# Relational graph layer with summed edge messages, ReLU, residual and LayerNorm

A Trainium2 kernel in Tile, and a series of changes to it. Each change is traced through the code, then its result is given.

`messages` multiplies each 128-node block by the three weight matrices, splits both message types into three BF16 pieces in `m3`, and writes them to the DRAM `table`, with the self term in `own`. For destination blocks 0 to 29, `place` gives each edge a slot by source block and writes `packed`; `packed_sums` spreads a row of it over all partitions, compares it with `pid1` to get a one-hot, picks messages from `m3` by matmul and sums them by destination in PSUM. Edges beyond 32 slots are gathered into `msg_s`, and blocks 30 to 48 are served by `gathered`, which reads `table` row by row. The parts are Python generators stepped against each other, and the framework derives the waits between engines and DMAs from the order in which instructions are traced. If `matched` differs from the number of edges, `sums_over_all` computes all output rows again from `table` and `own`.

## The reference

~~~python
import numpy as np
import jax
import jax.numpy as jnp
def _softmax(x, axis=-1):
    return jax.nn.softmax(x, axis=axis)
def _gelu(x):
    return jax.nn.gelu(x, approximate=True)
def _silu(x):
    return jax.nn.silu(x)
def _sigmoid(x):
    return jax.nn.sigmoid(x)
def _layernorm(x, axis=-1, eps=1e-05):
    m = jnp.mean(x, axis=axis, keepdims=True)
    v = jnp.var(x, axis=axis, keepdims=True)
    return (x - m) / jnp.sqrt(v + eps)
def _scatter_add(tgt, idx, src, axis=0):
    return tgt.at[idx].add(src)
def _segment_sum(src, seg, n):
    return jax.ops.segment_sum(src, seg, n)
kernel_name = 'mk_gnn_resnorm_d1_gnn_r8_bc10ac'
def setup_inputs(seed: int=0):
    np.random.seed(seed)
    _w = jnp.asarray
    def _rec_inputs():
        import jax
        import jax.numpy as jnp
        _gk = jax.random.key(seed)
        x = -0.0008691 + 1 * jax.random.normal(jax.random.fold_in(_gk, 1), (6250, 128), jnp.float32)
        src = jax.random.randint(jax.random.fold_in(_gk, 2), (100000,), 0, 6250, jnp.int32)
        dst = jax.random.randint(jax.random.fold_in(_gk, 3), (100000,), 0, 6250, jnp.int32)
        _o = jnp.argsort(dst, stable=True)
        src = src[_o]
        dst = dst[_o]
        edge_type_2 = jax.random.randint(jax.random.fold_in(_gk, 12), (100000,), 0, 2, jnp.int32)
        return (x, src, dst, edge_type_2)
    x, src, dst, edge_type_2 = _rec_inputs()
    def _L0_gnn_setup():
        import jax, jax.numpy as jnp
        import numpy as np
        IN_DIM = 128
        OUT_DIM = 128
        N_NODES = 1250
        N_EDGES = 80000
        key = jax.random.key(seed)
        ks = jax.random.split(key, 9)
        X = jax.random.normal(ks[0], (N_NODES, IN_DIM), dtype=jnp.float32)
        edge_index = jax.random.randint(ks[1], (2, N_EDGES), 0, N_NODES, dtype=jnp.int64)
        edge_types = jax.random.randint(ks[2], (N_EDGES,), 0, 2, dtype=jnp.int64)
        s = 1.0 / np.sqrt(IN_DIM)
        W_data = jax.random.uniform(ks[3], (OUT_DIM, IN_DIM), minval=-s, maxval=s, dtype=jnp.float32)
        b_data = jax.random.uniform(ks[4], (OUT_DIM,), minval=-s, maxval=s, dtype=jnp.float32)
        W_control = jax.random.uniform(ks[5], (OUT_DIM, IN_DIM), minval=-s, maxval=s, dtype=jnp.float32)
        b_control = jax.random.uniform(ks[6], (OUT_DIM,), minval=-s, maxval=s, dtype=jnp.float32)
        W_self = jax.random.uniform(ks[7], (OUT_DIM, IN_DIM), minval=-s, maxval=s, dtype=jnp.float32)
        b_self = jax.random.uniform(ks[8], (OUT_DIM,), minval=-s, maxval=s, dtype=jnp.float32)
        return {'X': X, 'edge_index': edge_index, 'edge_types': edge_types, 'W_data': W_data, 'b_data': b_data, 'W_control': W_control, 'b_control': b_control, 'W_self': W_self, 'b_self': b_self}
    _L0_gnn_all = _L0_gnn_setup()
    _L0_gnn_in = {k: v for k, v in _L0_gnn_all.items() if k in ('W_data', 'b_data', 'W_control', 'b_control', 'W_self', 'b_self')}
    del _L0_gnn_all
    return {'x': x, 'src': src, 'dst': dst, 'edge_type_2': edge_type_2, 'L0_gnn_W_data': _L0_gnn_in['W_data'], 'L0_gnn_b_data': _L0_gnn_in['b_data'], 'L0_gnn_W_control': _L0_gnn_in['W_control'], 'L0_gnn_b_control': _L0_gnn_in['b_control'], 'L0_gnn_W_self': _L0_gnn_in['W_self'], 'L0_gnn_b_self': _L0_gnn_in['b_self']}
def reference(x, src, dst, edge_type_2, L0_gnn_W_data, L0_gnn_b_data, L0_gnn_W_control, L0_gnn_b_control, L0_gnn_W_self, L0_gnn_b_self):
    import jax
    import jax.numpy as jnp
    def _L0_gnn_ref(X, edge_index, edge_types, W_data, b_data, W_control, b_control, W_self, b_self):
        import jax, jax.numpy as jnp
        import numpy as np
        IN_DIM = 128
        OUT_DIM = 128
        N_NODES = 1250
        N_EDGES = 80000
        src, dst = (edge_index[0], edge_index[1])
        Xs = X[src]
        m_data = Xs @ W_data.T + b_data
        m_ctrl = Xs @ W_control.T + b_control
        msg = jnp.where((edge_types == 0)[:, None], m_data, m_ctrl)
        agg = jax.ops.segment_sum(msg, dst, num_segments=X.shape[0])
        out = agg + (X @ W_self.T + b_self)
        return jax.nn.relu(out)
    edge_index = jnp.stack([src, dst])
    x = _layernorm(x + _L0_gnn_ref(x, edge_index, edge_type_2, L0_gnn_W_data, L0_gnn_b_data, L0_gnn_W_control, L0_gnn_b_control, L0_gnn_W_self, L0_gnn_b_self), axis=-1)
    return x
~~~

## The kernel

This version passes the check below.

~~~python
from contextlib import ExitStack
import concourse.bass as bass
import concourse.tile as tile
from concourse import mybir
from concourse.bass import ds
from concourse.masks import make_identity
from concourse._compat import with_exitstack
F32 = mybir.dt.float32
BF16 = mybir.dt.bfloat16
I32 = mybir.dt.int32
AF = mybir.ActivationFunctionType
ALU = mybir.AluOpType
AX = mybir.AxisListType
SP = mybir.EngineType.SP
PSUM = bass.MemoryType.PSUM
DRAM = bass.MemoryType.DRAM
P = 128
D = 128
D3 = 3 * D
N = 6250
E = 100000
NB = 49
NP = NB * P
NT = 2 * NB
KT = 18
WIN = KT * P
EC = 125
ER = E // EC
EPS = 1e-05
Q = 5
NPG = 6
NPB = Q * NPG
R = 32
NS = (NT + 3) // 4
CH = 6
MSG_BUFS = 6
SC = 25
LAG = 2
BAD = 1e6
@with_exitstack
def kernel_body(
    ctx: ExitStack,
    tc: tile.TileContext,
    x: bass.AP,
    xt: bass.AP,
    edges: bass.AP,
    w: bass.AP,
    bias: bass.AP,
    out: bass.AP,
):
    nc = tc.nc
    dram = ctx.enter_context(tc.tile_pool(name="dram", bufs=1, space=DRAM))
    const = ctx.enter_context(tc.tile_pool(name="const", bufs=1))
    table = dram.tile([NT * P, D3], BF16, name="table")
    own = dram.tile([NP, D], F32, name="own")
    packed = dram.tile([NPB, NT * R], BF16, name="packed")
    total = const.tile([1, 1], I32, name="total")
    def finish(h, parts, xs, work):
        s = work.tile([P, D], F32, name="s")
        nc.vector.tensor_add(s, parts[0], xs[:, 1, :])
        for part in parts[1:]:
            nc.vector.tensor_add(s, part, s)
        nc.vector.scalar_tensor_tensor(h, s, 0.0, xs[:, 0, :], op0=ALU.max, op1=ALU.add)
    def load_rows(b, work):
        xs = work.tile([P, 2, D], F32, name="xs", bufs=5)
        nc.sync.dma_start(xs[:, 0, :], x[b * P : (b + 1) * P, :])
        nc.sync.dma_start(xs[:, 1, :], own[b * P : (b + 1) * P, :])
        return xs
    def norm_and_store(h, b0, n, work):
        mv = work.tile([P, Q, 2], F32, name="mv")
        for j in range(n):
            st = work.tile([P, 6], F32, name="st")
            nc.vector.bn_stats(st, h[:, j, :])
            nc.vector.bn_aggr(mv[:, j, :], st)
        v = work.tile([P, Q], F32, name="v")
        nc.vector.tensor_scalar_add(v[:, :n], mv[:, :n, 1], EPS)
        s0 = work.tile([P, Q], F32, name="s0")
        nc.scalar.activation(s0[:, :n], v[:, :n], AF.Sqrt)
        r0 = work.tile([P, Q], F32, name="r0")
        nc.vector.reciprocal(r0[:, :n], s0[:, :n])
        q = work.tile([P, Q], F32, name="q")
        nc.vector.tensor_mul(q[:, :n], v[:, :n], r0[:, :n])
        nc.vector.tensor_add(q[:, :n], q[:, :n], s0[:, :n])
        rstd = work.tile([P, Q], F32, name="rstd")
        nc.vector.reciprocal(rstd[:, :n], q[:, :n])
        nc.vector.tensor_scalar_mul(rstd[:, :n], rstd[:, :n], 2.0)
        for j in range(n):
            nc.vector.tensor_scalar(h[:, j, :], h[:, j, :], mv[:, j, 0:1], rstd[:, j : j + 1],
                                    op0=ALU.subtract, op1=ALU.mult)
        n0 = b0 * P
        full = min(n, (N - n0) // P)
        if full:
            nc.sync.dma_start(
                out[n0 : n0 + full * P, :].rearrange("(b p) f -> p b f", p=P), h[:, :full, :]
            )
        if full < n:
            n1 = n0 + full * P
            nc.sync.dma_start(out[n1:N, :], h[: N - n1, full, :])
    with ExitStack() as main:
        sums_over_windows(main, tc, x, xt, edges, w, bias, table, own, packed, total,
                          finish, load_rows, norm_and_store)
    matched = nc.values_load(total[0:1, 0:1])
    with tc.If(matched != E), ExitStack() as rest:
        sums_over_all(rest, tc, edges, table, dram, finish, load_rows, norm_and_store)
def sums_over_windows(ctx, tc, x, xt, edges, w, bias, table, own, packed, total,
                      finish, load_rows, norm_and_store):
    nc = tc.nc
    V, A, G, T = nc.vector, nc.scalar, nc.gpsimd, nc.tensor
    const = ctx.enter_context(tc.tile_pool(name="consts", bufs=1))
    work = ctx.enter_context(tc.tile_pool(name="work", bufs=2))
    ps_g = ctx.enter_context(tc.tile_pool(name="ps_g", bufs=3, space=PSUM))
    ps_a = ctx.enter_context(tc.tile_pool(name="ps_a", bufs=1, space=PSUM))
    ctx.enter_context(tc.manual_schedule())
    r0 = const.tile([EC, 1], I32, name="r0")
    nc.sync.dma_start(r0, edges.rearrange("(p k) c -> p (k c)", p=EC)[:, 1:2])
    w_sb = const.tile([D, D3], F32, name="w_sb")
    A.dma_start(w_sb, w)
    b3 = const.tile([3, D3], F32, name="b3")
    A.dma_start(b3, bias.to_broadcast([3, D3]))
    iota_f = const.tile([P, 640], F32, name="iota_f")
    G.iota(iota_f, pattern=[[1, 640]], base=0, channel_multiplier=0,
           allow_small_or_imprecise_dtypes=True)
    pid = const.tile([P, 1], F32, name="pid")
    G.iota(pid, pattern=[[0, 1]], base=0, channel_multiplier=1,
           allow_small_or_imprecise_dtypes=True)
    bound_p = const.tile([NB, 1], F32, name="bound_p")
    V.tensor_scalar_mul(bound_p, pid[:NB], float(P))
    bound_f = const.tile([EC, NB], F32, name="bound_f")
    V.tensor_scalar_mul(bound_f, iota_f[:EC, :NB], float(P))
    pid1 = const.tile([P, 1], F32, name="pid1")
    V.tensor_scalar_add(pid1, pid, 1.0)
    iota_b = const.tile([P, P], BF16, name="iota_b")
    V.tensor_copy(iota_b, iota_f[:, :P])
    iota1_b = const.tile([P, P], BF16, name="iota1_b")
    V.tensor_scalar_add(iota1_b, iota_f[:, :P], 1.0)
    slot_f = const.tile([P, R], F32, name="slot_f")
    V.tensor_scalar_add(slot_f, iota_f[:, :R], 256.0)
    ones = const.tile([P, P], F32, name="ones")
    V.memset(ones, 1.0)
    ones_b = const.tile([P, P], BF16, name="ones_b")
    V.memset(ones_b, 1.0)
    ident = const.tile([P, P], F32, name="ident")
    V.tensor_scalar(ident, iota_f[:, :P], pid, None, op0=ALU.is_equal)
    tri = const.tile([P, P], BF16, name="tri")
    rest = const.tile([P, P], BF16, name="rest")
    tri_f = work.tile([P, P], F32, name="tri_f")
    V.tensor_scalar(tri_f, iota_f[:, :P], pid, None, op0=ALU.is_gt)
    V.scalar_tensor_tensor(tri_f, ident, 256.0, tri_f, op0=ALU.mult, op1=ALU.add)
    V.tensor_copy(tri, tri_f)
    V.tensor_scalar(rest, tri_f, -1.0, 1.0, op0=ALU.mult, op1=ALU.add)
    sel = const.tile([P, 4, NS], BF16, name="sel")
    for t in range(4):
        V.tensor_scalar(sel[:, t, :], iota_f[:, t : t + 4 * NS : 4], pid, None, op0=ALU.is_equal)
    base = const.tile([P, NB], I32, name="base")
    G.iota(base, pattern=[[P, NB]], base=0, channel_multiplier=0)
    fifth = const.tile([P, 2, Q], F32, name="fifth")
    for i in range(2):
        V.tensor_scalar_add(fifth[:, i, :], iota_f[:, :Q], 1.0)
    r0f = work.tile([EC, 1], F32, name="r0f")
    V.tensor_copy(r0f, r0)
    begun = work.tile([EC, NB], F32, name="begun")
    V.tensor_scalar(begun, bound_f, r0f, None, op0=ALU.is_gt)
    row_ps = ps_a.tile([P, 512], F32, name="small")
    T.matmul(row_ps[:NB, 0:1], begun, ones[:EC, 0:1], start=True, stop=True)
    row_f = work.tile([NB, 1], F32, name="row_f")
    V.tensor_scalar(row_f, row_ps[:NB, 0:1], -1.0, 0.0, op0=ALU.add, op1=ALU.max)
    row_i = work.tile([NB, 1], I32, name="row_i")
    V.tensor_copy(row_i, row_f)
    first = const.tile([1, NB], I32, name="first")
    with tc.tile_pool(name="early", bufs=1) as early:
        er = early.tile([NB, ER, 3], I32, name="er")
        G.indirect_dma_start(
            out=er.rearrange("p k c -> p (k c)"), out_offset=None,
            in_=edges.rearrange("(p k) c -> p (k c)", p=EC),
            in_offset=bass.IndirectOffsetOnAxis(ap=row_i[:, 0:1], axis=0),
        )
        dst_f = early.tile([NB, ER], F32, name="dst_f")
        V.tensor_copy(dst_f, er[:, :, 1])
        less = early.tile([NB, ER], F32, name="less")
        in_row = work.tile([NB, 1], F32, name="in_row")
        V.tensor_scalar(less, dst_f, bound_p, None, op0=ALU.is_lt, op1=ALU.add, accum_out=in_row)
    first_f = work.tile([NB, 1], F32, name="first_f")
    V.scalar_tensor_tensor(first_f, row_f, float(ER), in_row, op0=ALU.mult, op1=ALU.add)
    first_ps = ps_a.tile([P, 512], F32, name="small")
    T.matmul(first_ps[:1, :NB], first_f, ident[:NB, :NB], start=True, stop=True)
    V.tensor_scalar_min(first, first_ps[:1, :NB], float(E - WIN))
    win = const.tile([P, NB, KT, 3], I32, name="win")
    def load_window(b):
        at = nc.values_load(
            first[0:1, b : b + 1], engines=(SP,), min_val=0, max_val=E - WIN,
            skip_runtime_bounds_check_because="it counts edges and is held to E - WIN",
        )
        nc.sync.dma_start(
            win[:, b, :, :], edges[ds(at, WIN), :].rearrange("(p k) c -> p k c", p=P)
        )
    packed_blocks, gathered_blocks = list(range(NPB)), list(range(NPB, NB))
    load_window(NPB)
    for b in packed_blocks[:Q]:
        load_window(b)
    for i in range(max(NPB - Q, NB - NPB - 1)):
        for blocks in (packed_blocks[Q:], gathered_blocks[1:]):
            if i < len(blocks):
                load_window(blocks[i])
    m3 = const.tile([P, NT, D3], BF16, name="m3")
    m3v = m3.rearrange("p (t b) c -> p t b c", t=2)
    bias3 = const.tile([3, D3], BF16, name="bias3")
    part = work.tile([3, D3], BF16, name="part")
    left = work.tile([3, D3], F32, name="left")
    acc3 = work.tile([3, D3], F32, name="acc3")
    V.tensor_copy(part, b3)
    V.tensor_scalar_mul(acc3, part, ident[:3, 0:1])
    V.tensor_sub(left, b3, part)
    part2 = work.tile([3, D3], BF16, name="part2")
    V.tensor_copy(part2, left)
    V.scalar_tensor_tensor(acc3, part2, ident[:3, 1:2], acc3, op0=ALU.mult, op1=ALU.add)
    V.tensor_sub(left, left, part2)
    V.scalar_tensor_tensor(acc3, left, ident[:3, 2:3], acc3, op0=ALU.mult, op1=ALU.add)
    V.tensor_copy(bias3, acc3)
    def messages():
        GN = 7
        with tc.tile_pool(name="build", bufs=2) as build:
            for g in range(NB // GN):
                xt_sb = build.tile([D, GN, P], F32, name="xt_sb")
                A.dma_start(
                    xt_sb,
                    xt[:, g * GN * P : (g + 1) * GN * P].rearrange("f (b n) -> f b n", n=P),
                )
                own_sb = build.tile([P, GN, D], F32, name="own_sb")
                for j in range(GN):
                    b = g * GN + j
                    y = ps_g.tile([P, D3], F32, name="g_ps")
                    T.matmul(y, xt_sb[:, j, :], w_sb, start=True, stop=False)
                    T.matmul(y, ones_b[:3, :], bias3, start=False, stop=True)
                    y2 = y[:, : 2 * D].rearrange("p (t c) -> p t c", t=2)
                    hi, mid, lo = (m3v[:, :, b, i * D : (i + 1) * D] for i in range(3))
                    r1 = build.tile([P, 2, D], F32, name="r1", bufs=3)
                    A.copy(hi, y2)
                    A.copy(own_sb[:, j, :], y[:, 2 * D :])
                    V.tensor_sub(r1, y2, hi)
                    A.copy(mid, r1)
                    G.tensor_sub(lo, r1, mid)
                    yield
                rows = slice(g * GN * P, (g + 1) * GN * P)
                A.dma_start(own[rows, :].rearrange("(b p) c -> p b c", p=P), own_sb)
                for t in range(2):
                    n0 = t * NP + g * GN * P
                    A.dma_start(
                        table[n0 : n0 + GN * P, :].rearrange("(b p) c -> p b c", p=P),
                        m3v[:, t, g * GN : (g + 1) * GN, :],
                    )
    counts = const.tile([P, 1 + NPG], F32, name="counts")
    def fields(b0, n, count, pool):
        shape = [P, n, KT]
        bs = slice(b0, b0 + n)
        rel = pool.tile(shape, F32, name=f"rel{n}")
        V.tensor_sub(rel, win[:, bs, :, 1], base[:, bs, None].to_broadcast(shape))
        low = pool.tile(shape, F32, name=f"low{n}")
        V.tensor_single_scalar(low, rel, float(P), op=ALU.is_lt)
        inside = pool.tile(shape, F32, name=f"inside{n}")
        V.scalar_tensor_tensor(inside, rel, 0.0, low, op0=ALU.is_ge, op1=ALU.mult,
                               accum_out=count)
        return rel, inside
    def gathered():
        n = NB - NPB
        bs = slice(NPB, NB)
        rel, _ = fields(NPB, n, counts[:, 0:1], const)
        idx = const.tile([P, n, KT], I32, name="idx")
        far = work.tile([P, n, KT], I32, name="far", bufs=1)
        V.tensor_scalar(far, win[:, bs, :, 2], 0.0, float(NP), op0=ALU.not_equal, op1=ALU.mult)
        V.tensor_add(idx, far, win[:, bs, :, 0])
        chunks = [(j, k0) for j in range(n) for k0 in range(0, KT, CH)]
        msgs = {}
        def gather(c):
            if c < len(chunks):
                j, k0 = chunks[c]
                msgs[c] = late.tile([P, CH, D3], BF16, name="msg", bufs=MSG_BUFS)
                for k in range(CH):
                    G.indirect_dma_start(
                        out=msgs[c][:, k, :], out_offset=None, in_=table[:, :],
                        in_offset=bass.IndirectOffsetOnAxis(ap=idx[:, j, k0 + k : k0 + k + 1], axis=0),
                    )
        for c in range(MSG_BUFS - 1):
            gather(c)
        yield
        agg = h = None
        for c, (j, k0) in enumerate(chunks):
            gather(c + MSG_BUFS - 1)
            msg = msgs.pop(c)
            if k0 == 0:
                agg = ps_a.tile([P, D3], F32, name="agg_g")
                xs = load_rows(NPB + j, work)
            for k in range(CH):
                hot = work.tile([P, P], BF16, name="hot", bufs=4)
                V.tensor_scalar(hot, iota_b, rel[:, j, k0 + k : k0 + k + 1], None, op0=ALU.is_equal)
                T.matmul(agg, hot, msg[:, k, :], start=k0 + k == 0, stop=k0 + k == KT - 1)
                if k0 + k == KT - 1:
                    if j % Q == 0:
                        h = work.tile([P, Q, D], F32, name="h_g", bufs=1)
                    finish(h[:, j % Q, :], [agg[:, i * D : (i + 1) * D] for i in range(3)], xs, work)
                    if j % Q == Q - 1 or j == n - 1:
                        norm_and_store(h, NPB + j - j % Q, j % Q + 1, work)
                yield
    def spread(b):
        sp = late.tile([P, NT, R], BF16, name="rows", bufs=3)
        nc.sync.dma_start(sp.rearrange("p s r -> p (s r)"),
                          packed[b : b + 1, :].to_broadcast([P, NT * R]))
        return sp
    places = {}
    spills = {}
    rows = {}
    built = []
    def place(grp):
        b0 = grp * Q
        shape = [P, Q, KT]
        bs = slice(b0, b0 + Q)
        rel, inside = fields(b0, Q, counts[:, 1 + grp : 2 + grp], work)
        yield
        block = work.tile(shape, I32, name="block")
        V.tensor_single_scalar(block, win[:, bs, :, 0], 7, op=ALU.arith_shift_right)
        lo = work.tile(shape, I32, name="lo")
        V.tensor_single_scalar(lo, win[:, bs, :, 0], 127, op=ALU.bitwise_and)
        far = work.tile(shape, F32, name="far_p")
        V.tensor_scalar(far, win[:, bs, :, 2], 0.0, float(NB), op0=ALU.not_equal, op1=ALU.mult)
        yield
        st1 = work.tile(shape, F32, name="st1")
        V.scalar_tensor_tensor(st1, block, 1.0, far, op0=ALU.add, op1=ALU.add)
        lo1 = work.tile(shape, F32, name="lo1")
        V.tensor_scalar_add(lo1, lo, 1.0)
        code = work.tile(shape, F32, name="code")
        V.scalar_tensor_tensor(code, st1, float(P), lo1, op0=ALU.mult, op1=ALU.add)
        V.scalar_tensor_tensor(code, code, float(P), rel, op0=ALU.mult, op1=ALU.add)
        V.tensor_mul(st1, st1, inside)
        yield
        hots = {}
        slot = work.tile([P, KT, Q], F32, name="slot")
        acc = ps_a.tile([P, 512], F32, name="acc")
        acc_v = acc[:, : Q * NT].rearrange("p (q s) -> p q s", q=Q)
        vt = ps_a.tile([P, 512], F32, name="small")
        vt_v = vt[:, : Q * 2 * R].rearrange("p (q r) -> p q r", q=Q)
        KC = 3
        def scatter(k0):
            ks = slice(k0, k0 + KC)
            wide = [P, KC, Q, R]
            hr = work.tile(wide, BF16, name="hr")
            two = work.tile([P, KC, Q, 2 * R], BF16, name="two")
            V.tensor_tensor(hr, slot_f[:, None, None, :].to_broadcast(wide),
                            slot[:, ks, :, None].to_broadcast(wide), op=ALU.is_equal)
            for i, f in enumerate((lo1, rel)):
                V.tensor_tensor(
                    two[:, :, :, i * R : (i + 1) * R], hr,
                    f[:, :, ks].rearrange("p q k -> p k q")[:, :, :, None].to_broadcast(wide),
                    op=ALU.mult,
                )
                yield
            for k in range(k0, k0 + KC):
                for q in range(Q):
                    T.matmul(vt_v[:, q, :], hots[k][:, q, :], two[:, k - k0, q, :],
                             start=k == 0 and q == 0, stop=k == KT - 1, skip_group_check=True)
                yield
        pending = []
        for k in range(KT):
            hots[k] = hot = work.tile([P, Q, P], BF16, name="hot_st", bufs=3 * KC)
            for q in range(Q):
                V.tensor_scalar(hot[:, q, :], iota1_b, st1[:, q, k : k + 1], None,
                                op0=ALU.is_equal)
                if q == 1:
                    yield
            T.matmul(acc_v, tri, hot[:, :, :NT], start=k == 0, stop=False,
                     skip_group_check=True)
            yield
            V.tensor_reduce(slot[:, k, :], acc_v, axis=AX.X, op=ALU.max)
            if pending and next(pending[0], 1):
                pending.pop(0)
            yield
            T.matmul(acc_v, rest, hot[:, :, :NT], start=False, stop=k == KT - 1,
                     skip_group_check=True)
            if k % KC == KC - 1:
                pending.append(scatter(k - KC + 1))
            if pending and next(pending[0], 1):
                pending.pop(0)
        for s in pending:
            for _ in s:
                yield
        yield
        vs = work.tile([P, Q, 2 * R], BF16, name="vs")
        A.copy(vs, vt_v)
        nc.sync.dma_start(
            packed[b0 : b0 + Q, :].rearrange("q (s r) -> s q r", r=R), vs[:NT, :, :R]
        )
        yield
        while not built:
            yield
        rows[b0] = spread(b0)
        vd = ps_a.tile([P, 512], F32, name="small")
        vd_v = vd[:, : Q * NS].rearrange("p (q g) -> p q g", q=Q)
        for q in range(Q):
            for t in range(4):
                T.matmul(vd_v[t * R : (t + 1) * R, q, :], vs[:, q, R:], sel[:, t, :],
                         start=True, stop=True, skip_group_check=True)
        to = work.tile([P, Q, NS], F32, name="to")
        A.copy(to, vd_v)
        places[grp] = to
        yield
        over = work.tile([P, KT, Q], F32, name="over")
        V.tensor_single_scalar(over, slot, 256.0 + R, op=ALU.is_ge)
        n_over = work.tile([P, Q], F32, name="n_over")
        V.tensor_reduce(n_over, over.rearrange("p k q -> p q k"), axis=AX.X, op=ALU.add)
        full = work.tile([P, 1], F32, name="full")
        V.tensor_reduce(full, acc[:, : Q * NT], axis=AX.X, op=ALU.max)
        yield
        V.tensor_tensor(over, over, code.rearrange("p q k -> p k q"), op=ALU.mult)
        two_codes = work.tile([P, 2, Q], F32, name="two_codes")
        both = work.tile([P, Q], F32, name="both")
        V.tensor_reduce(two_codes[:, 0, :], over.rearrange("p k q -> p q k"), axis=AX.X, op=ALU.max)
        V.tensor_reduce(both, over.rearrange("p k q -> p q k"), axis=AX.X, op=ALU.add)
        V.tensor_sub(two_codes[:, 1, :], both, two_codes[:, 0, :])
        flags = work.tile([P, 2, Q], BF16, name="flags")
        V.tensor_single_scalar(flags, two_codes, 0.0, op=ALU.is_gt)
        yield
        flat = flags.rearrange("p i q -> p (i q)")
        n = 2 * Q
        pos = ps_a.tile([P, 512], F32, name="small")
        T.matmul(pos[:, :n], tri, flat, start=True, stop=False, skip_group_check=True)
        for c in range(n - 1):
            T.matmul(pos[:, c + 1 : n], ones_b, flat[:, c : c + 1].to_broadcast([P, n - 1 - c]),
                     start=False, stop=c == n - 2, skip_group_check=True)
        yield
        pos_sb = work.tile([P, 2 * Q], F32, name="pos_sb")
        V.tensor_copy(pos_sb, pos[:, :n])
        hs = work.tile([P, 2 * Q, R], BF16, name="hs")
        V.tensor_tensor(hs, slot_f[:, None, :].to_broadcast([P, n, R]),
                        pos_sb[:, :, None].to_broadcast([P, n, R]), op=ALU.is_equal)
        code_i = work.tile([P, 2, Q], I32, name="code_i")
        V.tensor_copy(code_i, two_codes)
        yield
        f4 = work.tile([P, 2, Q, 4], BF16, name="f4")
        fi = work.tile([P, 2, Q, 3], I32, name="fi")
        V.tensor_single_scalar(fi[:, :, :, 0], code_i, 127, op=ALU.bitwise_and)
        V.tensor_single_scalar(fi[:, :, :, 2], code_i, 7, op=ALU.arith_shift_right)
        V.tensor_scalar_add(fi[:, :, :, 2], fi[:, :, :, 2], -1.0)
        V.tensor_single_scalar(fi[:, :, :, 1], fi[:, :, :, 2], 127, op=ALU.bitwise_and)
        V.tensor_single_scalar(fi[:, :, :, 2], fi[:, :, :, 2], 7, op=ALU.arith_shift_right)
        V.tensor_copy(f4[:, :, :, :3], fi)
        V.tensor_copy(f4[:, :, :, 3], fifth)
        yield
        listed = ps_a.tile([P, 512], F32, name="small")
        f4v = f4.rearrange("p i q f -> p (i q) f")
        for c in range(n):
            T.matmul(listed[:R, :4], hs[:, c, :], f4v[:, c, :], start=c == 0, stop=c == n - 1,
                     skip_group_check=True)
        yield
        ls = work.tile([R, 4], F32, name="ls")
        V.tensor_copy(ls, listed[:R, :4])
        row = work.tile([R, 1], F32, name="row")
        V.tensor_scalar(row, ls[:, 2:3], -1.0, 0.0, op0=ALU.add, op1=ALU.max)
        row_i = work.tile([R, 1], I32, name="row_i")
        V.scalar_tensor_tensor(row_i, row, float(P), ls[:, 1:2], op0=ALU.mult, op1=ALU.add)
        dq = work.tile([R, 1], F32, name="dq")
        V.tensor_scalar(dq, ls[:, 3:4], float(P), -float(P), op0=ALU.mult, op1=ALU.add)
        V.tensor_add(dq, dq, ls[:, 0:1])
        hot_s = work.tile([R, Q * P], BF16, name="hot_s")
        V.tensor_scalar(hot_s, iota_f[:R, : Q * P], dq, None, op0=ALU.is_equal)
        msg_s = work.tile([R, D3], BF16, name="msg_s")
        G.indirect_dma_start(
            out=msg_s, out_offset=None, in_=table[:, :],
            in_offset=bass.IndirectOffsetOnAxis(ap=row_i[:, 0:1], axis=0),
        )
        spills[grp] = hot_s, msg_s
        yield
        bad = work.tile([P, 3], F32, name="bad")
        V.tensor_single_scalar(bad[:, 0:1], full, 256.0, op=ALU.is_ge)
        most = work.tile([P, 1], F32, name="most")
        V.tensor_reduce(most, n_over, axis=AX.X, op=ALU.max)
        V.tensor_single_scalar(bad[:, 1:2], most, 2.5, op=ALU.is_ge)
        V.tensor_reduce(most, pos_sb, axis=AX.X, op=ALU.max)
        V.tensor_single_scalar(bad[:, 2:3], most, 256.0 + R, op=ALU.is_ge)
        n_bad = work.tile([P, 1], F32, name="n_bad")
        V.tensor_reduce(n_bad, bad, axis=AX.X, op=ALU.add)
        V.scalar_tensor_tensor(counts[:, 1 + grp : 2 + grp], n_bad, -BAD,
                               counts[:, 1 + grp : 2 + grp], op0=ALU.mult, op1=ALU.add)
    def select(b, s0):
        s = rows[b][:, s0 : min(s0 + SC, NT), :]
        V.tensor_scalar(s, s, pid1, None, op0=ALU.is_equal)
    def packed_sums():
        todo = []
        for i in range(4):
            select(0, i * SC)
        h = None
        for b in range(NPB):
            grp, q = divmod(b, Q)
            if q == 0:
                h = work.tile([P, Q, D], F32, name="h_p", bufs=1)
            sp = rows.pop(b)
            to = places[grp]
            agg = ps_a.tile([P, D3], F32, name="agg_p", bufs=2)
            xs = load_rows(b, work)
            for g in range(NS):
                n = min(4, NT - 4 * g)
                g_ps = ps_g.tile([P, D3], F32, name="g_ps")
                for t in range(n):
                    T.matmul(g_ps[t * R : (t + 1) * R, :], sp[:, 4 * g + t, :], m3[:, 4 * g + t, :],
                             start=True, stop=True)
                hot = work.tile([P, P], BF16, name="hot_p", bufs=LAG + 2)
                V.tensor_scalar(hot[: n * R], iota_b[: n * R], to[: n * R, q, g : g + 1], None,
                                op0=ALU.is_equal)
                gs = work.tile([P, D3], BF16, name="gs", bufs=LAG + 2)
                A.copy(gs[: n * R], g_ps[: n * R])
                def sum_up(agg=agg, hot=hot, gs=gs, g=g, n=n, b=b, grp=grp, q=q, xs=xs, h=h):
                    T.matmul(agg, hot[: n * R], gs[: n * R], start=g == 0, stop=False)
                    if g < NS - 1:
                        return
                    hot_s, msg_s = spills[grp]
                    T.matmul(agg, hot_s[:, q * P : (q + 1) * P], msg_s, start=False, stop=True)
                    finish(h[:, q, :], [agg[:, i * D : (i + 1) * D] for i in range(3)], xs, work)
                    if q == Q - 1:
                        norm_and_store(h, grp * Q, Q, work)
                todo.append(sum_up)
                if len(todo) > LAG:
                    todo.pop(0)()
                if g == 4 and q < Q - 1:
                    rows[b + 1] = spread(b + 1)
                if g >= NS - 8 and g % 2 == 0 and b + 1 < NPB:
                    select(b + 1, (g - NS + 8) // 2 * SC)
                yield
        for s in todo:
            s()
    build, slots = messages(), place(0)
    for i, _ in enumerate(build):
        for _ in range(3 if i >= 14 else 0):
            next(slots, None)
    late = ctx.enter_context(tc.tile_pool(name="late", bufs=1))
    built.append(True)
    for _ in slots:
        pass
    stream = gathered()
    next(stream)
    n_ticks, n_tiles, ticks, tiles = NPB * NS, (NB - NPB) * KT, 0, 0
    slots = iter(())
    for _ in packed_sums():
        grp, at = divmod(ticks, Q * NS)
        if at == 0 and grp + 1 < NPG:
            slots = place(grp + 1)
        if at % 3 != 2:
            next(slots, None)
        if at == Q * NS - 10:
            for _ in slots:
                pass
        ticks += 1
        while tiles < n_tiles and (tiles + 2) * n_ticks < (ticks - 10) * n_tiles:
            next(stream, None)
            tiles += 1
    for _ in stream:
        pass
    total_ps = ps_a.tile([P, 512], F32, name="small")
    T.matmul(total_ps[:1, : 1 + NPG], ones[:, 0:1], counts, start=True, stop=True)
    total_f = work.tile([1, 1], F32, name="total_f")
    V.tensor_reduce(total_f, total_ps[:1, : 1 + NPG], axis=AX.X, op=ALU.add)
    V.tensor_copy(total, total_f)
def sums_over_all(ctx, tc, edges, table, dram, finish, load_rows, norm_and_store):
    nc = tc.nc
    const = ctx.enter_context(tc.tile_pool(name="const_all", bufs=1))
    work = ctx.enter_context(tc.tile_pool(name="work_all", bufs=2))
    ps = ctx.enter_context(tc.tile_pool(name="ps_all", bufs=1, space=PSUM))
    sums = dram.tile([N + P, D], F32, name="sums")
    ident = const.tile([P, P], F32, name="ident")
    make_identity(nc, ident)
    earlier = const.tile([P, P], F32, name="earlier")
    nc.vector.memset(earlier, 1.0)
    nc.gpsimd.affine_select(earlier, earlier, pattern=[[-1, P]], compare_op=ALU.is_gt,
                            fill=0.0, base=0, channel_multiplier=1)
    spare = const.tile([P, 1], F32, name="spare")
    nc.gpsimd.iota(spare, pattern=[[0, 1]], base=N, channel_multiplier=1,
                   allow_small_or_imprecise_dtypes=True)
    zero = const.tile([P, D], F32, name="zero")
    nc.vector.memset(zero, 0.0)
    for n0 in range(0, N + P, P):
        n = min(P, N + P - n0)
        nc.sync.dma_start(sums[n0 : n0 + n, :], zero[:n])
    with tc.For_i(0, E, EC) as i:
        e = work.tile([EC, 3], I32, name="e")
        nc.sync.dma_start(e, edges[ds(i, EC), :])
        far = work.tile([EC, 1], I32, name="far")
        nc.vector.tensor_scalar(far, e[:, 2:3], 0.0, float(NP), op0=ALU.not_equal, op1=ALU.mult)
        idx1 = work.tile([EC, 1], I32, name="idx1")
        nc.vector.tensor_add(idx1, far, e[:, 0:1])
        m3 = work.tile([EC, 3, D], BF16, name="m3")
        nc.gpsimd.indirect_dma_start(
            out=m3.rearrange("p i d -> p (i d)"), out_offset=None, in_=table[:, :],
            in_offset=bass.IndirectOffsetOnAxis(ap=idx1[:, 0:1], axis=0),
        )
        m = work.tile([EC, D], F32, name="m")
        nc.vector.tensor_add(m, m3[:, 0, :], m3[:, 1, :])
        nc.vector.tensor_add(m, m, m3[:, 2, :])
        to = work.tile([EC, 1], F32, name="to")
        nc.vector.tensor_copy(to, e[:, 1:2])
        to_ps = ps.tile([EC, EC], F32, name="to_ps")
        nc.tensor.transpose(to_ps, to.to_broadcast([EC, EC]), ident[:EC, :EC])
        same = work.tile([EC, EC], F32, name="same")
        nc.vector.tensor_single_scalar(same, to_ps, to, op=ALU.is_equal)
        again = work.tile([EC, EC], F32, name="again")
        n_again = work.tile([EC, 1], F32, name="n_again")
        nc.vector.scalar_tensor_tensor(again, same, 1.0, earlier[:EC, :EC], op0=ALU.mult,
                                       op1=ALU.mult, accum_out=n_again)
        away = work.tile([EC, 1], F32, name="away")
        nc.vector.tensor_sub(away, spare[:EC], to)
        nc.vector.scalar_tensor_tensor(away, n_again, 0.0, away, op0=ALU.is_gt, op1=ALU.mult)
        dest = work.tile([EC, 1], I32, name="dest")
        nc.vector.tensor_add(dest, away, to)
        sum_ps = ps.tile([EC, D], F32, name="sum_ps")
        nc.tensor.matmul(sum_ps, same, m, start=True, stop=True)
        sm = work.tile([EC, D], F32, name="sm")
        nc.scalar.copy(sm, sum_ps)
        nc.gpsimd.indirect_dma_start(
            out=sums[:, :], out_offset=bass.IndirectOffsetOnAxis(ap=dest[:, 0:1], axis=0),
            in_=sm, in_offset=None, compute_op=ALU.add,
        )
    for b0 in range(0, NB, Q):
        n = min(Q, NB - b0)
        h = work.tile([P, Q, D], F32, name="h")
        for j in range(n):
            s_in = work.tile([P, D], F32, name="s_in")
            nc.sync.dma_start(s_in, sums[(b0 + j) * P : (b0 + j + 1) * P, :])
            finish(h[:, j, :], [s_in], load_rows(b0 + j, work), work)
        norm_and_store(h, b0, n, work)
def kernel(x, src, dst, edge_type_2, L0_gnn_W_data, L0_gnn_b_data, L0_gnn_W_control,
           L0_gnn_b_control, L0_gnn_W_self, L0_gnn_b_self):
    import numpy as np
    import concourse.bacc as bacc
    from concourse.bass_utils import run_bass_kernel_spmd
    x = np.asarray(x)
    rows = np.zeros((NP, D), x.dtype)
    rows[:N] = x
    weights = (L0_gnn_W_data, L0_gnn_W_control, L0_gnn_W_self)
    biases = (L0_gnn_b_data, L0_gnn_b_control, L0_gnn_b_self)
    arrays = {
        "in_x": rows,
        "in_xt": np.ascontiguousarray(rows.T),
        "in_edges": np.stack([np.asarray(a) for a in (src, dst, edge_type_2)], axis=1),
        "in_w": np.ascontiguousarray(np.concatenate([np.asarray(a).T for a in weights], axis=1)),
        "in_bias": np.concatenate([np.asarray(a) for a in biases])[None, :],
    }
    nc = bacc.Bacc("TRN2", target_bir_lowering=False, num_devices=1)
    args = [
        nc.dram_tensor(name, a.shape, mybir.dt.from_np(a.dtype), kind="ExternalInput").ap()
        for name, a in arrays.items()
    ]
    args.append(nc.dram_tensor("out_0", (N, D), F32, kind="ExternalOutput").ap())
    with tile.TileContext(nc) as tc:
        kernel_body(tc, *args)
    r = run_bass_kernel_spmd(nc, [arrays], core_ids=[0])
    return r.results[0]["out_0"]
~~~

## The check

Each version is built for the chip and then run in the instruction-level simulator with its race detector on. The run must end, and the outputs must be finite and agree with the reference within bounds. A version can fail by a data race (a PSUM bank conflict among them), a semaphore race, a deadlock, NaN or inf, wrong values, a read of memory that it has not written, or a refusal by the build. The simulator fills memory that was never written with NaN and refuses most reads of bytes that still belong to an earlier tile. Tile gives a tile its slot at its first write; tiles of one tag take their slots in the order in which the code first writes them, while other ready work may be reordered; a deadlock over slots is found when the kernel is built.

## Change 1, to the kernel above

~~~diff
--- before.py
+++ after.py
@@ -34,7 +34,6 @@
 NS = (NT + 3) // 4
 CH = 6
 MSG_BUFS = 6
-SC = 25
 LAG = 2
 BAD = 1e6
 @with_exitstack
@@ -238,7 +237,7 @@
                     A.copy(own_sb[:, j, :], y[:, 2 * D :])
                     V.tensor_sub(r1, y2, hi)
                     A.copy(mid, r1)
-                    G.tensor_sub(lo, r1, mid)
+                    V.tensor_sub(lo, r1, mid)
                     yield
                 rows = slice(g * GN * P, (g + 1) * GN * P)
                 A.dma_start(own[rows, :].rearrange("(b p) c -> p b c", p=P), own_sb)
@@ -300,14 +299,8 @@
                     if j % Q == Q - 1 or j == n - 1:
                         norm_and_store(h, NPB + j - j % Q, j % Q + 1, work)
                 yield
-    def spread(b):
-        sp = late.tile([P, NT, R], BF16, name="rows", bufs=3)
-        nc.sync.dma_start(sp.rearrange("p s r -> p (s r)"),
-                          packed[b : b + 1, :].to_broadcast([P, NT * R]))
-        return sp
     places = {}
     spills = {}
-    rows = {}
     built = []
     def place(grp):
         b0 = grp * Q
@@ -388,9 +381,6 @@
             packed[b0 : b0 + Q, :].rearrange("q (s r) -> s q r", r=R), vs[:NT, :, :R]
         )
         yield
-        while not built:
-            yield
-        rows[b0] = spread(b0)
         vd = ps_a.tile([P, 512], F32, name="small")
         vd_v = vd[:, : Q * NS].rearrange("p (q g) -> p q g", q=Q)
         for q in range(Q):
@@ -460,6 +450,8 @@
         V.tensor_add(dq, dq, ls[:, 0:1])
         hot_s = work.tile([R, Q * P], BF16, name="hot_s")
         V.tensor_scalar(hot_s, iota_f[:R, : Q * P], dq, None, op0=ALU.is_equal)
+        while not built:
+            yield
         msg_s = work.tile([R, D3], BF16, name="msg_s")
         G.indirect_dma_start(
             out=msg_s, out_offset=None, in_=table[:, :],
@@ -478,13 +470,14 @@
         V.tensor_reduce(n_bad, bad, axis=AX.X, op=ALU.add)
         V.scalar_tensor_tensor(counts[:, 1 + grp : 2 + grp], n_bad, -BAD,
                                counts[:, 1 + grp : 2 + grp], op0=ALU.mult, op1=ALU.add)
-    def select(b, s0):
-        s = rows[b][:, s0 : min(s0 + SC, NT), :]
-        V.tensor_scalar(s, s, pid1, None, op0=ALU.is_equal)
+    def spread(b):
+        sp = late.tile([P, NT, R], BF16, name="rows", bufs=3)
+        nc.sync.dma_start(sp.rearrange("p s r -> p (s r)"),
+                          packed[b : b + 1, :].to_broadcast([P, NT * R]))
+        return sp
     def packed_sums():
         todo = []
-        for i in range(4):
-            select(0, i * SC)
+        rows = {0: spread(0)}
         h = None
         for b in range(NPB):
             grp, q = divmod(b, Q)
@@ -494,6 +487,10 @@
             to = places[grp]
             agg = ps_a.tile([P, D3], F32, name="agg_p", bufs=2)
             xs = load_rows(b, work)
+            SC = 25
+            for s0 in range(0, NT, SC):
+                s = sp[:, s0 : min(s0 + SC, NT), :]
+                V.tensor_scalar(s, s, pid1, None, op0=ALU.is_equal)
             for g in range(NS):
                 n = min(4, NT - 4 * g)
                 g_ps = ps_g.tile([P, D3], F32, name="g_ps")
@@ -517,10 +514,10 @@
                 todo.append(sum_up)
                 if len(todo) > LAG:
                     todo.pop(0)()
-                if g == 4 and q < Q - 1:
+                if g == NS // 2 and b + 1 < NPB and (q < Q - 1):
                     rows[b + 1] = spread(b + 1)
-                if g >= NS - 8 and g % 2 == 0 and b + 1 < NPB:
-                    select(b + 1, (g - NS + 8) // 2 * SC)
+                if g == NS - 1 and b + 1 < NPB and q == Q - 1:
+                    rows[b + 1] = spread(b + 1)
                 yield
         for s in todo:
             s()
@@ -532,6 +529,7 @@
     built.append(True)
     for _ in slots:
         pass
+    late = ctx.enter_context(tc.tile_pool(name="late", bufs=1))
     stream = gathered()
     next(stream)
     n_ticks, n_tiles, ticks, tiles = NPB * NS, (NB - NPB) * KT, 0, 0
@@ -540,9 +538,8 @@
         grp, at = divmod(ticks, Q * NS)
         if at == 0 and grp + 1 < NPG:
             slots = place(grp + 1)
-        if at % 3 != 2:
-            next(slots, None)
-        if at == Q * NS - 10:
+        next(slots, None)
+        if at == Q * NS - 8:
             for _ in slots:
                 pass
         ticks += 1
~~~

The change moves one subtraction in `messages` to the vector engine, moves the `built` wait in `place` to just before the `msg_s` gather, gives `packed_sums` its own `rows` and comparison, and steps `place` every tick. Two things are to be checked: whether every `spread(b)` is issued after the write of its row of `packed`, and whether both pools named `late` fit without disturbing live tiles.

`place(grp)` writes its five rows of `packed` from `vs`. `rows = {0: spread(0)}` runs when `packed_sums` is first stepped, after `for _ in slots:` has drained `place(0)`. The spread at `g == NS // 2` asks for `(q < Q - 1)`, so b + 1 is in b's own group, already written. The next group's first block is spread at `g == NS - 1` with q = 4, tick 124; `place(grp + 1)` starts at tick 0, steps every tick and is drained at `Q * NS - 8`, tick 117. Each read follows its write in program order, and the framework waits for that write.

Only `gather` and `spread` take tiles from `late`. Between the two openings only `place(0)` runs, and its `msg_s` comes from `work`, so the first pool holds nothing. The second, opened after `build` closed, holds `rows`, 3 × 98 × 32 × 2 = 18,816 bytes, and `msg`, 6 × 6 × 384 × 2 = 27,648: the bytes of the kernel's single `late`, beside the same other pools. `next(stream)` and `spread(0)` look the name up after the second assignment.

Verdict: it passes the check.

Result: the version passed the check.

## Change 2, on top of change 1

~~~diff
--- before.py
+++ after.py
@@ -523,9 +523,8 @@
             s()
     build, slots = messages(), place(0)
     for i, _ in enumerate(build):
-        for _ in range(3 if i >= 14 else 0):
+        for _ in range(3):
             next(slots, None)
-    late = ctx.enter_context(tc.tile_pool(name="late", bufs=1))
     built.append(True)
     for _ in slots:
         pass
~~~

The change advances `place(0)` three steps after every step of `messages`, from the first one, and drops the earlier of the two openings of `late`. Two things are to be checked: whether the `msg_s` gather of `place(0)` is issued only after all of `table` has been written, and whether every tile taken from `late` is requested after its remaining opening.

`messages` yields 49 times, once per block, and issues two `table` writes after every seventh block. The last two are issued when `for i, _ in enumerate(build):` resumes it once more and it ends. `place(0)` now gets three steps per yield. Its code ahead of `while not built:` contains 70 yields, so step 71, at i = 23, enters that loop, and the steps up to 147 only yield there. `built.append(True)` stands behind the build loop, so the gather into `msg_s` is traced by `for _ in slots:`, after all 14 writes of `table`, and the framework makes it wait for them. What `place(0)` reads sooner, `win` blocks 0 to 4 and the constants, is written by lines above the loop.

Tiles come from `late` only in `gather` and `spread`, and `place` calls neither. The remaining opening follows the drain. `next(stream)` stands behind it, and `spread(0)` runs on the first step of `packed_sums`, later still. Both functions look the name up when called, so each tile finds the pool open.

Verdict: it passes the check.

Result: the version passed the check.

## Change 3, to the kernel above

~~~diff
--- before.py
+++ after.py
@@ -517,10 +517,10 @@
                 todo.append(sum_up)
                 if len(todo) > LAG:
                     todo.pop(0)()
-                if g == 4 and q < Q - 1:
+                if g == NS // 2 and b + 1 < NPB and (q < Q - 1):
                     rows[b + 1] = spread(b + 1)
-                if g >= NS - 8 and g % 2 == 0 and b + 1 < NPB:
-                    select(b + 1, (g - NS + 8) // 2 * SC)
+                if g == NS - 1 and b + 1 < NPB and q == Q - 1:
+                    rows[b + 1] = spread(b + 1)
                 yield
         for s in todo:
             s()
~~~

The change moves the in-group `spread(b + 1)` to the middle of a block, adds one at the last step of a group, and removes the `select(b + 1, ...)` calls. Two things are to be checked: whether every `rows[b]` has been compared with `pid1` before its matmuls read it, and whether three `rows` buffers suffice when `place` also spreads a group's first block.

`packed` holds for each slot its source row plus one, from `lo1`, and `spread` copies that to all 128 partitions. `select` makes a one-hot of it by comparing with `pid1`. `select(0, i * SC)` covers block 0, and after the diff no other line calls `select`. For b = 1 to 29, `rows.pop(b)` returns raw codes, 0 to 128, equal on every partition. A matmul computes `lhsT.T @ rhs` (the Trainium skill, TensorE: Matmul & The Clock Gate), so a slot's row of `g_ps` is its code times the sum of all 128 messages of the source block.

The in-group spreads come at ticks 12, 37, 62 and 87, `place` spreads in its 64th step, tick 94, and the added line at tick 124. At tick 94 three tiles are held: q = 3, q = 4 and the next group's first. By tick 124 the matmuls of q = 3 are all issued, so three buffers suffice.

Output rows 128 to 3839 are therefore wrong. `matched` comes from `counts`, which no line here touches, so the fallback does not replace them.

Verdict: it gives wrong values.

Result: the version gave wrong values.

~~~text
output 0 (6250, 128): relative error 9.976e-01 (under 2e-2 is asked for); farthest at (2000, 76): 4.953007698059082 for -2.016303300857544
~~~

## Change 4, on top of change 2

~~~diff
--- before.py
+++ after.py
@@ -34,6 +34,7 @@
 NS = (NT + 3) // 4
 CH = 6
 MSG_BUFS = 6
+SC = 25
 LAG = 2
 BAD = 1e6
 @with_exitstack
@@ -301,7 +302,6 @@
                 yield
     places = {}
     spills = {}
-    built = []
     def place(grp):
         b0 = grp * Q
         shape = [P, Q, KT]
@@ -450,8 +450,6 @@
         V.tensor_add(dq, dq, ls[:, 0:1])
         hot_s = work.tile([R, Q * P], BF16, name="hot_s")
         V.tensor_scalar(hot_s, iota_f[:R, : Q * P], dq, None, op0=ALU.is_equal)
-        while not built:
-            yield
         msg_s = work.tile([R, D3], BF16, name="msg_s")
         G.indirect_dma_start(
             out=msg_s, out_offset=None, in_=table[:, :],
@@ -525,7 +523,6 @@
     for i, _ in enumerate(build):
         for _ in range(3):
             next(slots, None)
-    built.append(True)
     for _ in slots:
         pass
     late = ctx.enter_context(tc.tile_pool(name="late", bufs=1))
~~~

The change removes the `built` list, its append and the wait on it in `place`, and adds a module-level `SC`. Two things are to be checked: whether the `msg_s` gather of `place(0)` comes after every write of `table` it may read, and whether the `SC` that `packed_sums` uses is still assigned before its selection loop.

`place(0)` is stepped three times per yield of `messages`. Its yields are 3 before the loop over k, 54 in it, 4 for the last `scatter`, then one each up to `listed`: 70. The gather into `msg_s` is in step 71, which falls at i = 23. `messages` writes `table` seven blocks at a time, when resumed after a group's last yield, so at i = 23 it has issued groups 0 to 2. Blocks 21 to 48 of each type are still unwritten.

The framework orders the gather after the writes traced before it; writes traced later wait for the gather instead. Unused entries of `row_i` point at row 0, which is written. The others are overflow edges of destination blocks 0 to 4: 490 cells average 21 edges, and some pass the 32 slots. Those with a source in blocks 21 to 48 read DRAM that nothing has written, and the simulator has NaN there.

`SC` is harmless: `packed_sums` assigns its own `SC = 25` before the selection loop, hiding the module's.

Verdict: it produces NaN or inf.

Result: the version produced NaN or inf.

~~~text
NonfiniteError: table_60 has 768 nan elements, 6.25% of the runs that the gather moves
~~~

## Change 5, on top of change 2

~~~diff
--- before.py
+++ after.py
@@ -487,10 +487,6 @@
             to = places[grp]
             agg = ps_a.tile([P, D3], F32, name="agg_p", bufs=2)
             xs = load_rows(b, work)
-            SC = 25
-            for s0 in range(0, NT, SC):
-                s = sp[:, s0 : min(s0 + SC, NT), :]
-                V.tensor_scalar(s, s, pid1, None, op0=ALU.is_equal)
             for g in range(NS):
                 n = min(4, NT - 4 * g)
                 g_ps = ps_g.tile([P, D3], F32, name="g_ps")
~~~

The change deletes from `packed_sums` the loop that compares `sp` with `pid1` in place, along with the local `SC`. Two things are to be checked: whether `sp` holds a one-hot selection of source rows when the `g_ps` matmuls read it, and whether each row of `gs` is the single message that `hot` sends to its destination.

`sp` is filled by the DMA in `spread`, which copies one row of `packed` to all 128 partitions. That row holds for each slot the value of `lo1`, the source row within its block plus one, or 0 for an empty slot. The deleted loop was the only writer between this DMA and the matmuls, and the only reader of `pid1`. The `g_ps` matmuls now read the codes themselves: a slot for source row 9 holds 10 on every partition, where the comparison would leave 1 on partition 9 and 0 elsewhere.

Each `g_ps` matmul contracts over the 128 partitions of `m3[:, 4 * g + t, :]`, so that slot's row is 10 times the sum of all 128 messages of the block. `gs` copies it and `hot`, built from `to`, adds it to the right destination. The destination is right and the message is not.

All of blocks 0 to 29 go through `packed_sums`, so output rows 0 to 3839 are finite but wrong. `matched` is summed from `counts`, which counts edges and not messages, so the fallback is not entered.

Verdict: it gives wrong values.

Result: the version gave wrong values.

~~~text
output 0 (6250, 128): relative error 1.014e+00 (under 2e-2 is asked for); farthest at (2000, 76): 4.953007698059082 for -2.016303300857544
~~~
